# A change to a kernel

A Trainium2 kernel in Tile for eight cores. Each change is traced through the code before it is run; then its result is given, and at the end why.

## The kernel

This version passes the check below.

~~~python
import concourse.bass as bass
import concourse.tile as tile
from concourse import mybir
from concourse.replica_groups import get_cc_xor_peer_info
F32 = mybir.dt.float32
BF = mybir.dt.bfloat16
ALU = mybir.AluOpType
ACT = mybir.ActivationFunctionType
AX = mybir.AxisListType
ALL = ("core_a", "core_b", "hbm")
def input_shard_spec():
    return {"x": (ALL, None, None), "adj": (ALL, None, None)}
def kernel(tc, ins, outs):
    nc = tc.nc
    out = outs[0]
    x, adj = ins["x"], ins["adj"]
    v, s, g, pe = nc.vector, nc.scalar, nc.gpsimd, nc.tensor
    with (
        tc.tile_pool(name="const", bufs=1) as cp,
        tc.tile_pool(name="work", bufs=2) as wp,
        tc.tile_pool(name="small", bufs=2) as sp,
        tc.psum_pool(name="ps", bufs=8) as pp,
    ):
        def bank(shape, dt=F32):
            return pp.tile(shape, dt, tag="b", name="b")
        xs, adjs = [], []
        for n in range(2):
            xs.append(cp.tile([128, 4, 256], BF, name=f"x{n}"))
            adjs.append(cp.tile([128, 4, 512], BF, name=f"adj{n}"))
        w1 = cp.tile([128, 4, 256], BF, name="w1")
        w2 = cp.tile([128, 2, 512], BF, name="w2")
        ew = cp.tile([128, 2, 4, 256], BF, name="ew")
        ow = cp.tile([128, 2, 256], BF, name="ow")
        rw = cp.tile([128, 2, 4], BF, name="rw")
        b1c = cp.tile([128, 4], BF, name="b1c")
        ebc = cp.tile([128, 4, 2], BF, name="ebc")
        gam = cp.tile([128, 512], BF, name="gam")
        bet = cp.tile([128, 512], BF, name="bet")
        b2b = cp.tile([128, 256], BF, name="b2b")
        rbb = cp.tile([128, 4], BF, name="rbb")
        obb = cp.tile([128, 256], BF, name="obb")
        nwb = cp.tile([128, 256], BF, name="nwb")
        def row(name):
            t = ins[name]
            return t[:].rearrange("(o f) -> o f", o=1).partition_broadcast(128)
        g.dma_start(out=xs[0][:], in_=x[0].rearrange("(p j) d -> p j d", j=4))
        for j in range(4):
            nc.sync.dma_start(
                out=adjs[0][:, j, :], in_=adj[0].rearrange("(p j) d -> p j d", j=4)[:, j, :]
            )
        nc.sync.dma_start(out=w1[:], in_=ins["L0_gnn_W1"][:, :].rearrange("(a p) d -> p a d", p=128))
        nc.sync.dma_start(out=w2[:], in_=ins["L0_gnn_W2"][:, :].rearrange("(a p) d -> p a d", p=128))
        ident = cp.tile([128, 128], BF, name="ident")
        v.memset(ident[:], 0.0)
        g.affine_select(
            out=ident[:], in_=ident[:], compare_op=ALU.not_equal, fill=1.0, base=0,
            pattern=[[-1, 128]], channel_multiplier=1,
        )
        onec = cp.tile([128, 1], BF, name="onec")
        v.memset(onec[:], 1.0)
        mhalf = cp.tile([128, 4], F32, name="mhalf")
        v.memset(mhalf[:], -0.5)
        wins0 = cp.tile([128, 4], F32, name="wins0")
        for e in range(4):
            v.memset(wins0[:, e:e + 1], float(e))
        g.dma_start(out=gam[:], in_=row("L0_gnn_gamma"))
        g.dma_start(out=bet[:], in_=row("L0_gnn_beta"))
        nc.sync.dma_start(out=b1c[:], in_=ins["L0_gnn_b1"][:].rearrange("(a p) -> p a", p=128))
        nc.sync.dma_start(out=xs[1][:], in_=x[1].rearrange("(p j) d -> p j d", j=4))
        nc.sync.dma_start(out=adjs[1][:], in_=adj[1].rearrange("(p j) d -> p j d", j=4))
        g.dma_start(out=b2b[:], in_=row("L0_gnn_b2"))
        nc.sync.dma_start(out=rw[:], in_=ins["L0_ffn_router_w"][:, :].rearrange("(a p) e -> p a e", p=128))
        for e in range(4):
            nc.sync.dma_start(out=ew[:, :, e, :], in_=ins["L0_ffn_expert_w"][e].rearrange("(a p) h -> p a h", p=128))
        nc.sync.dma_start(out=ebc[:], in_=ins["L0_ffn_expert_b"][:, :].rearrange("e (a p) -> p e a", p=128))
        nc.sync.dma_start(out=ow[:], in_=ins["L0_ffn_out_w"][:, :].rearrange("(a p) h -> p a h", p=128))
        g.dma_start(out=rbb[:], in_=row("L0_ffn_router_b"))
        g.dma_start(out=obb[:], in_=row("L0_ffn_out_b"))
        g.dma_start(out=nwb[:], in_=row("L0_ffn_norm_w"))
        def rsqrt(dst, src, scale, eps):
            w = dst.shape[-1]
            t = sp.tile([128, w], F32, name="rsq_t")
            g.tensor_scalar(out=t[:], in0=src, scalar1=scale, scalar2=eps, op0=ALU.mult, op1=ALU.add)
            g.tensor_tensor(out=dst, in0=t[:], in1=mhalf[:, :w], op=ALU.pow)
        def layernorm(src, dst, tag):
            st = sp.tile([128, 4, 6], F32, name=f"st_{tag}")
            mv = sp.tile([128, 4, 2], F32, name=f"mv_{tag}")
            rs = sp.tile([128, 4], F32, name=f"rs_{tag}")
            for j in range(4):
                v.bn_stats(out=st[:, j, :], in_=src[:, j, :])
                v.bn_aggr(out=mv[:, j, :], in_=st[:, j, :])
            rsqrt(rs[:], mv[:, :, 1], 1.0, 1e-5)
            for j in range(4):
                v.tensor_scalar(
                    out=dst[:, j, :], in0=src[:, j, :], scalar1=mv[:, j, 0:1], scalar2=rs[:, j:j + 1],
                    op0=ALU.subtract, op1=ALU.mult,
                )
        HT, HB, Gm, dn, dnb, xln, xb = [], [], [], [], [], [], []
        def prep(n):
            ht = wp.tile([128, 4, 512], BF, name="ht")
            hb = wp.tile([128, 4, 512], BF, name="hb")
            cnt = sp.tile([128, 4], F32, name="cnt")
            be = sp.tile([128, 4], F32, name="be")
            wc = sp.tile([128, 4], BF, name="wc")
            for kk in range(2):
                tp = bank([128, 2, 512], BF)
                for k2 in range(2):
                    k = 2 * kk + k2
                    for j in range(4):
                        pe.transpose(
                            out=tp[:, k2, j * 128:(j + 1) * 128],
                            in_=adjs[n][:, j, k * 128:(k + 1) * 128], identity=ident[:],
                        )
                s.copy(out=wc[:, 2 * kk:2 * kk + 2], in_=tp[:, :, 0])
                for k2 in range(2):
                    k = 2 * kk + k2
                    v.tensor_scalar(
                        out=ht[:, k, :], in0=tp[:, k2, :], scalar1=0.0, scalar2=0.0,
                        op0=ALU.not_equal, op1=ALU.add, accum_out=cnt[:, k:k + 1],
                    )
            v.tensor_scalar(out=be[:], in0=cnt[:], scalar1=1.0, scalar2=None, op0=ALU.max)
            v.reciprocal(out=be[:], in_=be[:])
            for k in range(4):
                v.tensor_scalar(out=hb[:, k, :], in0=ht[:, k, :], scalar1=be[:, k:k + 1], scalar2=None, op0=ALU.mult)
            dps = bank([128, 4])
            for j in range(4):
                for k in range(4):
                    pe.matmul(dps[:, j:j + 1], lhsT=ht[:, k, j * 128:(j + 1) * 128], rhs=wc[:, k:k + 1],
                              start=(k == 0), stop=(k == 3))
            d0 = sp.tile([128, 4], F32, name="d0")
            v.tensor_scalar(out=d0[:], in0=dps[:], scalar1=1.2e-38, scalar2=None, op0=ALU.max)
            v.reciprocal(out=d0[:], in_=d0[:])
            dnc = sp.tile([128, 4], F32, name="dnc")
            v.scalar_tensor_tensor(out=dnc[:], in0=dps[:], scalar=0.0, in1=d0[:], op0=ALU.is_gt, op1=ALU.mult)
            dnh = sp.tile([128, 4], BF, name="dnh")
            v.tensor_copy(out=dnh[:], in_=dnc[:])
            dbp = bank([128, 512])
            for j in range(4):
                pe.matmul(dbp[:, j * 128:(j + 1) * 128], lhsT=dnh[:, j:j + 1].to_broadcast([128, 128]), rhs=ident[:],
                          start=True, stop=True)
            db = wp.tile([128, 512], BF, name="db")
            s.copy(out=db[:], in_=dbp[:])
            gs = wp.tile([128, 4, 512], BF, name="gs")
            for i in range(4):
                gp = bank([128, 512 - 128 * i])
                for k in range(4):
                    pe.matmul(gp[:], lhsT=ht[:, k, i * 128:(i + 1) * 128], rhs=hb[:, k, i * 128:512],
                              start=(k == 0), stop=(k == 3))
                if i % 2 == 0:
                    s.copy(out=gs[:, i, i * 128:512], in_=gp[:])
                else:
                    v.tensor_copy(out=gs[:, i, i * 128:512], in_=gp[:])
            lp = bank([128, 6, 128], BF)
            o = 0
            for i in range(1, 4):
                o0 = o
                for j in range(i):
                    pe.transpose(out=lp[:, o, :], in_=gs[:, j, i * 128:(i + 1) * 128], identity=ident[:])
                    o += 1
                v.tensor_copy(out=gs[:, i, 0:i * 128], in_=lp[:, o0:o, :].rearrange("p a b -> p (a b)"))
            HT.append(ht); Gm.append(gs); dn.append(dnc); dnb.append(db)
        def ln1(n):
            xl = wp.tile([128, 4, 256], BF, name="xln")
            layernorm(xs[n], xl, "a")
            xbt = wp.tile([128, 4, 256], BF, name="xb")
            for j in range(4):
                g.tensor_tensor(out=xbt[:, j, :], in0=xs[n][:, j, :], in1=b2b[:], op=ALU.add)
            g.tensor_tensor(out=xbt[:], in0=xbt[:], in1=xl[:], op=ALU.add)
            xln.append(xl); xb.append(xbt)
        w1t = cp.tile([128, 2, 512], BF, name="w1t")
        w2t = cp.tile([128, 4, 256], BF, name="w2t")
        bWb = cp.tile([128, 256], F32, name="bWb")
        def weights():
            tp = bank([128, 2, 512], BF)
            for d in range(2):
                for a in range(4):
                    pe.transpose(out=tp[:, d, a * 128:(a + 1) * 128], in_=w1[:, a, d * 128:(d + 1) * 128],
                                 identity=ident[:])
            s.copy(out=w1t[:], in_=tp[:])
            w2g = cp.tile([128, 2, 512], F32, name="w2g")
            w2b = cp.tile([128, 2, 512], BF, name="w2b")
            sm = cp.tile([128, 2], F32, name="w2sum")
            bw = cp.tile([128, 2], F32, name="w2bw")
            w2c = cp.tile([128, 2, 512], BF, name="w2c")
            for a in range(2):
                v.scalar_tensor_tensor(out=w2g[:, a, :], in0=w2[:, a, :], scalar=1.0, in1=gam[:], op0=ALU.mult,
                                       op1=ALU.mult, accum_out=sm[:, a:a + 1])
                v.scalar_tensor_tensor(out=w2b[:, a, :], in0=w2[:, a, :], scalar=1.0, in1=bet[:], op0=ALU.mult,
                                       op1=ALU.mult, accum_out=bw[:, a:a + 1])
            v.tensor_scalar(out=sm[:], in0=sm[:], scalar1=1.0 / 512, scalar2=None, op0=ALU.mult)
            for a in range(2):
                v.tensor_scalar(out=w2c[:, a, :], in0=w2g[:, a, :], scalar1=sm[:, a:a + 1], scalar2=None,
                                op0=ALU.subtract)
            bwh = cp.tile([128, 2], BF, name="w2bwh")
            v.tensor_copy(out=bwh[:], in_=bw[:])
            tp2 = bank([128, 4, 256], BF)
            for h in range(4):
                for a in range(2):
                    pe.transpose(out=tp2[:, h, a * 128:(a + 1) * 128], in_=w2c[:, a, h * 128:(h + 1) * 128],
                                 identity=ident[:])
            s.copy(out=w2t[:], in_=tp2[:])
            bp = bank([128, 256])
            for a in range(2):
                pe.matmul(bp[:, a * 128:(a + 1) * 128], lhsT=bwh[:, a:a + 1].to_broadcast([128, 128]), rhs=ident[:],
                          start=True, stop=True)
            s.copy(out=bWb[:], in_=bp[:])
        x2s, xfs, xfo, ress = [], [], [], []
        def gnn(n):
            gs, xl = Gm[n], xln[n]
            tt = wp.tile([128, 2, 512], BF, name="tt")
            for d in range(2):
                tps = bank([128, 512])
                for k in range(4):
                    pe.matmul(tps[:], lhsT=xl[:, k, d * 128:(d + 1) * 128], rhs=gs[:, k, :],
                              start=(k == 0), stop=(k == 3))
                v.tensor_tensor(out=tt[:, d, :], in0=tps[:], in1=dnb[n][:], op=ALU.mult)
            rt = wp.tile([128, 4, 512], BF, name="rt")
            sq = wp.tile([128, 4, 512], BF, name="sq")
            for h in range(4):
                zp = bank([128, 512])
                for d in range(2):
                    pe.matmul(zp[:], lhsT=w1t[:, d, h * 128:(h + 1) * 128], rhs=tt[:, d, :],
                              start=(d == 0), stop=(d == 1))
                s.activation(out=rt[:, h, :], in_=zp[:], func=ACT.Relu, bias=b1c[:, h:h + 1])
                v.tensor_tensor(out=sq[:, h, :], in0=rt[:, h, :], in1=rt[:, h, :], op=ALU.mult)
            stp = bank([128, 8])
            for j in range(4):
                for h in range(4):
                    pe.matmul(stp[:, j:j + 1], lhsT=rt[:, h, j * 128:(j + 1) * 128], rhs=onec[:],
                              start=(h == 0), stop=(h == 3))
                for h in range(4):
                    pe.matmul(stp[:, 4 + j:5 + j], lhsT=sq[:, h, j * 128:(j + 1) * 128], rhs=onec[:],
                              start=(h == 0), stop=(h == 3))
            mu = sp.tile([128, 8], F32, name="mu")
            v.tensor_scalar(out=mu[:], in0=stp[:], scalar1=1.0 / 512, scalar2=None, op0=ALU.mult)
            m2 = sp.tile([128, 4], F32, name="m2")
            v.tensor_tensor(out=m2[:], in0=mu[:, 0:4], in1=mu[:, 0:4], op=ALU.mult)
            v.tensor_tensor(out=m2[:], in0=mu[:, 4:8], in1=m2[:], op=ALU.subtract)
            v.tensor_scalar(out=m2[:], in0=m2[:], scalar1=0.0, scalar2=None, op0=ALU.max)
            rs = sp.tile([128, 4], F32, name="rsg")
            rsqrt(rs[:], m2[:], 1.0, 1e-5)
            y0 = wp.tile([128, 4, 256], BF, name="y0")
            for jj in range(2):
                yp = bank([128, 2, 256])
                for j2 in range(2):
                    j = 2 * jj + j2
                    for h in range(4):
                        pe.matmul(yp[:, j2, :], lhsT=rt[:, h, j * 128:(j + 1) * 128], rhs=w2t[:, h, :],
                                  start=(h == 0), stop=(h == 3))
                for j2 in range(2):
                    j = 2 * jj + j2
                    v.scalar_tensor_tensor(out=y0[:, j, :], in0=yp[:, j2, :], scalar=rs[:, j:j + 1], in1=bWb[:],
                                           op0=ALU.mult, op1=ALU.add)
            x2 = wp.tile([128, 4, 256], BF, name="x2")
            for jj in range(2):
                op_ = bank([128, 2, 256])
                for j2 in range(2):
                    j = 2 * jj + j2
                    for k in range(4):
                        pe.matmul(op_[:, j2, :], lhsT=gs[:, k, j * 128:(j + 1) * 128], rhs=y0[:, k, :],
                                  start=(k == 0), stop=(k == 3))
                for j2 in range(2):
                    j = 2 * jj + j2
                    v.scalar_tensor_tensor(out=x2[:, j, :], in0=op_[:, j2, :], scalar=dn[n][:, j:j + 1],
                                           in1=xb[n][:, j, :], op0=ALU.mult, op1=ALU.add)
            x2s.append(x2)
        def ffn(n):
            x2 = x2s[n]
            xf = wp.tile([128, 4, 256], BF, name="xf")
            layernorm(x2, xf, "b")
            xo = wp.tile([128, 4, 256], BF, name="xo")
            for j in range(4):
                g.tensor_tensor(out=xo[:, j, :], in0=xf[:, j, :], in1=obb[:], op=ALU.add)
            tp = bank([128, 2, 512], BF)
            for j in range(4):
                for d in range(2):
                    pe.transpose(out=tp[:, d, j * 128:(j + 1) * 128], in_=xf[:, j, d * 128:(d + 1) * 128],
                                 identity=ident[:])
            xt = wp.tile([128, 2, 512], BF, name="xt")
            s.copy(out=xt[:], in_=tp[:])
            lp = bank([128, 4, 4])
            for j in range(4):
                for d in range(2):
                    pe.matmul(lp[:, j, :], lhsT=xt[:, d, j * 128:(j + 1) * 128], rhs=rw[:, d, :],
                              start=(d == 0), stop=(d == 1))
            L = sp.tile([128, 4, 4], F32, name="L")
            v.tensor_tensor(out=L[:], in0=lp[:], in1=rbb[:].unsqueeze(1).to_broadcast([128, 4, 4]), op=ALU.add)
            w = sp.tile([128, 4, 4], F32, name="wins")
            first = True
            for sh in range(1, 4):
                c = 4 - sh
                gt = sp.tile([128, 4, c], F32, name=f"gt{sh}")
                v.tensor_tensor(out=gt[:], in0=L[:, :, 0:c], in1=L[:, :, sh:4], op=ALU.is_ge)
                if first:
                    base = wins0[:].unsqueeze(1)
                    v.tensor_tensor(out=w[:, :, 0:c], in0=gt[:], in1=base[:, :, 0:c].to_broadcast([128, 4, c]), op=ALU.add)
                    v.memset(w[:, :, 3:4], 3.0)
                    first = False
                else:
                    v.tensor_tensor(out=w[:, :, 0:c], in0=w[:, :, 0:c], in1=gt[:], op=ALU.add)
                v.tensor_tensor(out=w[:, :, sh:4], in0=w[:, :, sh:4], in1=gt[:], op=ALU.subtract)
            sel = sp.tile([128, 4, 4], F32, name="sel")
            v.tensor_scalar(out=sel[:], in0=w[:], scalar1=1.5, scalar2=None, op0=ALU.is_ge)
            sl = sp.tile([128, 4, 4], F32, name="sl")
            v.tensor_tensor(out=sl[:], in0=sel[:], in1=L[:], op=ALU.mult)
            S = sp.tile([128, 4], F32, name="S")
            v.tensor_reduce(out=S[:], in_=sl[:], axis=AX.X, op=ALU.add)
            th = sp.tile([128, 4, 4], F32, name="th")
            v.scalar_tensor_tensor(out=th[:], in0=S[:].unsqueeze(2).to_broadcast([128, 4, 4]), scalar=-0.5, in1=L[:],
                                   op0=ALU.mult, op1=ALU.add)
            s.activation(out=th[:], in_=th[:], func=ACT.Tanh)
            v.tensor_scalar(out=th[:], in0=th[:], scalar1=0.5, scalar2=0.5, op0=ALU.mult, op1=ALU.add)
            mk = sp.tile([128, 4, 4], BF, name="mk")
            v.tensor_tensor(out=mk[:], in0=th[:], in1=sel[:], op=ALU.mult)
            cb = wp.tile([128, 2, 512], BF, name="cb")
            for e in range(4):
                mp = bank([128, 512])
                for j in range(4):
                    pe.matmul(mp[:, j * 128:(j + 1) * 128], lhsT=mk[:, j, e:e + 1].to_broadcast([128, 128]),
                              rhs=ident[:], start=True, stop=True)
                mb = wp.tile([128, 512], BF, name="mb")
                s.copy(out=mb[:], in_=mp[:])
                ht = wp.tile([128, 2, 512], BF, name="hte")
                for hh in range(2):
                    ep = bank([128, 512])
                    for d in range(2):
                        pe.matmul(ep[:], lhsT=ew[:, d, e, hh * 128:(hh + 1) * 128], rhs=xt[:, d, :],
                                  start=(d == 0), stop=(d == 1))
                    s.activation(out=ht[:, hh, :], in_=ep[:], func=ACT.Silu, bias=ebc[:, e, hh:hh + 1])
                mbb = mb[:].unsqueeze(1).to_broadcast([128, 2, 512])
                if e == 0:
                    v.tensor_tensor(out=cb[:], in0=ht[:], in1=mbb, op=ALU.mult)
                else:
                    v.tensor_tensor(out=ht[:], in0=ht[:], in1=mbb, op=ALU.mult)
                    v.tensor_tensor(out=cb[:], in0=cb[:], in1=ht[:], op=ALU.add)
            res = wp.tile([128, 4, 256], BF, name="res")
            y = wp.tile([128, 4, 256], BF, name="y")
            ys = wp.tile([128, 4, 256], BF, name="ys")
            yn = wp.tile([128, 4, 256], BF, name="yn")
            ss = sp.tile([128, 4], F32, name="ss")
            ri = sp.tile([128, 4], F32, name="ri")
            for j in range(4):
                fp = bank([128, 256])
                for hh in range(2):
                    pe.matmul(fp[:], lhsT=cb[:, hh, j * 128:(j + 1) * 128], rhs=ow[:, hh, :],
                              start=(hh == 0), stop=(hh == 1))
                v.tensor_tensor(out=y[:, j, :], in0=fp[:], in1=xo[:, j, :], op=ALU.add)
                s.activation(out=ys[:, j, :], in_=y[:, j, :], func=ACT.Square, accum_out=ss[:, j:j + 1])
                g.tensor_tensor(out=yn[:, j, :], in0=y[:, j, :], in1=nwb[:], op=ALU.mult)
            rsqrt(ri[:], ss[:], 1.0 / 256, 1e-6)
            for j in range(4):
                v.scalar_tensor_tensor(out=res[:, j, :], in0=yn[:, j, :], scalar=ri[:, j:j + 1], in1=x2[:, j, :],
                                       op0=ALU.mult, op1=ALU.add)
            ress.append(res)
        recv = cp.tile([128, 7, 2, 1024], BF, name="recv")
        prep(0)
        ln1(0)
        weights()
        gnn(0)
        prep(1)
        ln1(1)
        ffn(0)
        gnn(1)
        ffn(1)
        Pool, SP = mybir.EngineType.Pool, mybir.EngineType.SP
        with tc.collective(replica_groups=[list(range(8))], shared_outs=[recv[:]], sems=2) as cc:
            for n in range(2):
                for arm in tc.SwitchCoreId([Pool, SP], n=512):
                    r = arm.logical % 8
                    if r == 0:
                        nc.sync.dma_start(out=out[n].rearrange("(p j) d -> p (j d)", j=4), in_=ress[n][:].rearrange("p j d -> p (j d)"))
                        inc = 0
                        for q in range(1, 8):
                            inc += get_cc_xor_peer_info(arm.logical % 128 + q, q, node_id_4=arm.node_id_4).peer_dma_mask.bit_count()
                        cc.wait_entry_barrier(synchronizes=[recv[:]])
                        cc.wait_inc(cc.sems[n], inc, acquire=[recv[:, :, n, :]])
                        for q in range(1, 8):
                            nc.sync.dma_start(out=out[2 * q + n].rearrange("(p j) d -> p (j d)", j=4), in_=recv[:, q - 1, n, :])
                    else:
                        info = get_cc_xor_peer_info(arm.logical % 128, r, node_id_4=arm.node_id_4)
                        cc.remote_dma(
                            recv[:, r - 1, n, :], ress[n][:].rearrange("p j d -> p (j d)"), remote_sem=cc.sems[n],
                            pid=info.peer_pid, routing_id=info.peer_routing_id, dma_engine_mask=info.peer_dma_mask,
                        )
~~~

## The check

Each version is built for the chip and then run in the instruction-level simulator with its race detector on. The run must end, and the outputs must be finite and agree with the reference within bounds. A version can fail by a data race, a semaphore race, a deadlock, NaN or inf, wrong values, a read of memory that it has not written, or a refusal by the build. The simulator fills memory that was never written with NaN and refuses most reads of bytes that still belong to an earlier tile. Tile gives a tile its slot at its first write; tiles of one tag take their slots in the order in which the code first writes them, while other ready work may be reordered; a deadlock over slots is found when the kernel is built.

## Change 1, to the kernel above

~~~diff
--- before.py
+++ after.py
@@ -43,15 +43,29 @@
         def row(name):
             t = ins[name]
             return t[:].rearrange("(o f) -> o f", o=1).partition_broadcast(128)
-        g.dma_start(out=xs[0][:], in_=x[0].rearrange("(p j) d -> p j d", j=4))
-        for j in range(4):
-            nc.sync.dma_start(
-                out=adjs[0][:, j, :], in_=adj[0].rearrange("(p j) d -> p j d", j=4)[:, j, :]
-            )
+        s.preload_act_table_set("silu_and_others")
+        adj0 = adj[0].rearrange("(p j) d -> p j d", j=4)
+        nc.sync.dma_start(out=xs[0][:], in_=x[0].rearrange("(p j) d -> p j d", j=4))
+        for jj in range(2):
+            nc.sync.dma_start(out=adjs[0][:, 2 * jj:2 * jj + 2, :], in_=adj0[:, 2 * jj:2 * jj + 2, :])
         nc.sync.dma_start(out=w1[:], in_=ins["L0_gnn_W1"][:, :].rearrange("(a p) d -> p a d", p=128))
+        nc.sync.dma_start(out=xs[1][:], in_=x[1].rearrange("(p j) d -> p j d", j=4))
+        nc.sync.dma_start(out=adjs[1][:], in_=adj[1].rearrange("(p j) d -> p j d", j=4))
         nc.sync.dma_start(out=w2[:], in_=ins["L0_gnn_W2"][:, :].rearrange("(a p) d -> p a d", p=128))
+        nc.sync.dma_start(out=b1c[:], in_=ins["L0_gnn_b1"][:].rearrange("(a p) -> p a", p=128))
+        nc.sync.dma_start(out=gam[:], in_=row("L0_gnn_gamma"))
+        nc.sync.dma_start(out=bet[:], in_=row("L0_gnn_beta"))
+        nc.sync.dma_start(out=b2b[:], in_=row("L0_gnn_b2"))
+        nc.sync.dma_start(out=rw[:], in_=ins["L0_ffn_router_w"][:, :].rearrange("(a p) e -> p a e", p=128))
+        nc.sync.dma_start(out=rbb[:], in_=row("L0_ffn_router_b"))
+        nc.sync.dma_start(out=ebc[:], in_=ins["L0_ffn_expert_b"][:, :].rearrange("e (a p) -> p e a", p=128))
+        for e in range(4):
+            nc.sync.dma_start(out=ew[:, :, e, :], in_=ins["L0_ffn_expert_w"][e].rearrange("(a p) h -> p a h", p=128))
+        nc.sync.dma_start(out=ow[:], in_=ins["L0_ffn_out_w"][:, :].rearrange("(a p) h -> p a h", p=128))
+        nc.sync.dma_start(out=obb[:], in_=row("L0_ffn_out_b"))
+        nc.sync.dma_start(out=nwb[:], in_=row("L0_ffn_norm_w"))
         ident = cp.tile([128, 128], BF, name="ident")
-        v.memset(ident[:], 0.0)
+        g.memset(ident[:], 0.0)
         g.affine_select(
             out=ident[:], in_=ident[:], compare_op=ALU.not_equal, fill=1.0, base=0,
             pattern=[[-1, 128]], channel_multiplier=1,
@@ -60,68 +74,70 @@
         v.memset(onec[:], 1.0)
         mhalf = cp.tile([128, 4], F32, name="mhalf")
         v.memset(mhalf[:], -0.5)
-        wins0 = cp.tile([128, 4], F32, name="wins0")
-        for e in range(4):
-            v.memset(wins0[:, e:e + 1], float(e))
-        g.dma_start(out=gam[:], in_=row("L0_gnn_gamma"))
-        g.dma_start(out=bet[:], in_=row("L0_gnn_beta"))
-        nc.sync.dma_start(out=b1c[:], in_=ins["L0_gnn_b1"][:].rearrange("(a p) -> p a", p=128))
-        nc.sync.dma_start(out=xs[1][:], in_=x[1].rearrange("(p j) d -> p j d", j=4))
-        nc.sync.dma_start(out=adjs[1][:], in_=adj[1].rearrange("(p j) d -> p j d", j=4))
-        g.dma_start(out=b2b[:], in_=row("L0_gnn_b2"))
-        nc.sync.dma_start(out=rw[:], in_=ins["L0_ffn_router_w"][:, :].rearrange("(a p) e -> p a e", p=128))
-        for e in range(4):
-            nc.sync.dma_start(out=ew[:, :, e, :], in_=ins["L0_ffn_expert_w"][e].rearrange("(a p) h -> p a h", p=128))
-        nc.sync.dma_start(out=ebc[:], in_=ins["L0_ffn_expert_b"][:, :].rearrange("e (a p) -> p e a", p=128))
-        nc.sync.dma_start(out=ow[:], in_=ins["L0_ffn_out_w"][:, :].rearrange("(a p) h -> p a h", p=128))
-        g.dma_start(out=rbb[:], in_=row("L0_ffn_router_b"))
-        g.dma_start(out=obb[:], in_=row("L0_ffn_out_b"))
-        g.dma_start(out=nwb[:], in_=row("L0_ffn_norm_w"))
-        def rsqrt(dst, src, scale, eps):
+        thr = cp.tile([128, 4, 4], F32, name="thr")
+        v.memset(thr[:], 0.0)
+        for i in range(4):
+            v.memset(thr[:, i, i:i + 1], 1.0)
+            if i:
+                v.memset(thr[:, i, 0:i], -1.2e-38)
+        def rsqrt(dst, src, eps, floor=None):
             w = dst.shape[-1]
-            t = sp.tile([128, w], F32, name="rsq_t")
-            g.tensor_scalar(out=t[:], in0=src, scalar1=scale, scalar2=eps, op0=ALU.mult, op1=ALU.add)
+            t = sp.tile([128, w], F32, name=f"rsq_t{w}")
+            if floor is None:
+                g.tensor_scalar(out=t[:], in0=src, scalar1=eps, scalar2=None, op0=ALU.add)
+            else:
+                g.tensor_scalar(out=t[:], in0=src, scalar1=floor, scalar2=eps, op0=ALU.max, op1=ALU.add)
             g.tensor_tensor(out=dst, in0=t[:], in1=mhalf[:, :w], op=ALU.pow)
-        def layernorm(src, dst, tag):
+        def layernorm(src, dst, tag, eng=None):
             st = sp.tile([128, 4, 6], F32, name=f"st_{tag}")
             mv = sp.tile([128, 4, 2], F32, name=f"mv_{tag}")
             rs = sp.tile([128, 4], F32, name=f"rs_{tag}")
-            for j in range(4):
-                v.bn_stats(out=st[:, j, :], in_=src[:, j, :])
-                v.bn_aggr(out=mv[:, j, :], in_=st[:, j, :])
-            rsqrt(rs[:], mv[:, :, 1], 1.0, 1e-5)
-            for j in range(4):
-                v.tensor_scalar(
+            for jj in range(2):
+                for j in (2 * jj, 2 * jj + 1):
+                    v.bn_stats(out=st[:, j, :], in_=src[:, j, :])
+                    v.bn_aggr(out=mv[:, j, :], in_=st[:, j, :])
+                rsqrt(rs[:, 2 * jj:2 * jj + 2], mv[:, 2 * jj:2 * jj + 2, 1], 1e-5)
+            for j in range(4):
+                (eng or v).tensor_scalar(
                     out=dst[:, j, :], in0=src[:, j, :], scalar1=mv[:, j, 0:1], scalar2=rs[:, j:j + 1],
                     op0=ALU.subtract, op1=ALU.mult,
                 )
-        HT, HB, Gm, dn, dnb, xln, xb = [], [], [], [], [], [], []
-        def prep(n):
+        st_ = [dict(), dict()]
+        def prep_h(n):
+            hs = wp.tile([128, 4, 512], BF, name="hs")
+            for j in range(4):
+                v.tensor_scalar(out=hs[:, j, :], in0=adjs[n][:, j, :], scalar1=0.0, scalar2=None, op0=ALU.not_equal)
             ht = wp.tile([128, 4, 512], BF, name="ht")
-            hb = wp.tile([128, 4, 512], BF, name="hb")
-            cnt = sp.tile([128, 4], F32, name="cnt")
-            be = sp.tile([128, 4], F32, name="be")
-            wc = sp.tile([128, 4], BF, name="wc")
+            cps = bank([128, 8])
             for kk in range(2):
                 tp = bank([128, 2, 512], BF)
                 for k2 in range(2):
                     k = 2 * kk + k2
                     for j in range(4):
-                        pe.transpose(
-                            out=tp[:, k2, j * 128:(j + 1) * 128],
-                            in_=adjs[n][:, j, k * 128:(k + 1) * 128], identity=ident[:],
-                        )
-                s.copy(out=wc[:, 2 * kk:2 * kk + 2], in_=tp[:, :, 0])
-                for k2 in range(2):
-                    k = 2 * kk + k2
-                    v.tensor_scalar(
-                        out=ht[:, k, :], in0=tp[:, k2, :], scalar1=0.0, scalar2=0.0,
-                        op0=ALU.not_equal, op1=ALU.add, accum_out=cnt[:, k:k + 1],
-                    )
-            v.tensor_scalar(out=be[:], in0=cnt[:], scalar1=1.0, scalar2=None, op0=ALU.max)
+                        pe.transpose(out=tp[:, k2, j * 128:(j + 1) * 128], in_=hs[:, j, k * 128:(k + 1) * 128],
+                                     identity=ident[:])
+                if kk == 0:
+                    s.copy(out=ht[:, 0:2, :], in_=tp[:])
+                else:
+                    v.tensor_copy(out=ht[:, 2:4, :], in_=tp[:])
+            for k in range(4):
+                for j in range(4):
+                    pe.matmul(cps[:, k:k + 1], lhsT=hs[:, j, k * 128:(k + 1) * 128], rhs=onec[:],
+                              start=(j == 0), stop=(j == 3))
+                pe.matmul(cps[:, 4 + k:5 + k], lhsT=adjs[n][:, 0, k * 128:(k + 1) * 128], rhs=ident[:, 0:1],
+                          start=True, stop=True)
+            be = sp.tile([128, 4], F32, name="be")
+            wc = sp.tile([128, 4], BF, name="wc")
+            v.tensor_scalar(out=be[:], in0=cps[:, 0:4], scalar1=1.0, scalar2=None, op0=ALU.max)
+            v.tensor_copy(out=wc[:], in_=cps[:, 4:8])
             v.reciprocal(out=be[:], in_=be[:])
-            for k in range(4):
-                v.tensor_scalar(out=hb[:, k, :], in0=ht[:, k, :], scalar1=be[:, k:k + 1], scalar2=None, op0=ALU.mult)
+            st_[n].update(hs=hs, ht=ht, be=be, wc=wc)
+        def ln1(n):
+            xl = wp.tile([128, 4, 256], BF, name="xln")
+            layernorm(xs[n], xl, "a")
+            st_[n].update(xl=xl)
+        def deg(n):
+            ht, wc = st_[n]["ht"], st_[n]["wc"]
             dps = bank([128, 4])
             for j in range(4):
                 for k in range(4):
@@ -140,50 +156,46 @@
                           start=True, stop=True)
             db = wp.tile([128, 512], BF, name="db")
             s.copy(out=db[:], in_=dbp[:])
-            gs = wp.tile([128, 4, 512], BF, name="gs")
-            for i in range(4):
-                gp = bank([128, 512 - 128 * i])
-                for k in range(4):
-                    pe.matmul(gp[:], lhsT=ht[:, k, i * 128:(i + 1) * 128], rhs=hb[:, k, i * 128:512],
-                              start=(k == 0), stop=(k == 3))
-                if i % 2 == 0:
-                    s.copy(out=gs[:, i, i * 128:512], in_=gp[:])
-                else:
-                    v.tensor_copy(out=gs[:, i, i * 128:512], in_=gp[:])
-            lp = bank([128, 6, 128], BF)
-            o = 0
-            for i in range(1, 4):
-                o0 = o
-                for j in range(i):
-                    pe.transpose(out=lp[:, o, :], in_=gs[:, j, i * 128:(i + 1) * 128], identity=ident[:])
-                    o += 1
-                v.tensor_copy(out=gs[:, i, 0:i * 128], in_=lp[:, o0:o, :].rearrange("p a b -> p (a b)"))
-            HT.append(ht); Gm.append(gs); dn.append(dnc); dnb.append(db)
-        def ln1(n):
-            xl = wp.tile([128, 4, 256], BF, name="xln")
-            layernorm(xs[n], xl, "a")
+            st_[n].update(dn=dnc, db=db)
+        def xbias(n):
             xbt = wp.tile([128, 4, 256], BF, name="xb")
             for j in range(4):
                 g.tensor_tensor(out=xbt[:, j, :], in0=xs[n][:, j, :], in1=b2b[:], op=ALU.add)
-            g.tensor_tensor(out=xbt[:], in0=xbt[:], in1=xl[:], op=ALU.add)
-            xln.append(xl); xb.append(xbt)
+                g.tensor_tensor(out=xbt[:, j, :], in0=xbt[:, j, :], in1=st_[n]["xl"][:, j, :], op=ALU.add)
+            st_[n].update(xb=xbt)
+        def edges(n, src):
+            hs, be = st_[n]["hs"], st_[n]["be"]
+            ms = wp.tile([128, 4, 256], BF, name="ms")
+            for kk in range(2):
+                mp = bank([128, 2, 256])
+                for k2 in range(2):
+                    k = 2 * kk + k2
+                    for j in range(4):
+                        pe.matmul(mp[:, k2, :], lhsT=hs[:, j, k * 128:(k + 1) * 128], rhs=src[:, j, :],
+                                  start=(j == 0), stop=(j == 3))
+                for k2 in range(2):
+                    k = 2 * kk + k2
+                    s.activation(out=ms[:, k, :], in_=mp[:, k2, :], func=ACT.Copy, scale=be[:, k:k + 1])
+            return ms
         w1t = cp.tile([128, 2, 512], BF, name="w1t")
         w2t = cp.tile([128, 4, 256], BF, name="w2t")
         bWb = cp.tile([128, 256], F32, name="bWb")
-        def weights():
+        def weights1():
             tp = bank([128, 2, 512], BF)
             for d in range(2):
                 for a in range(4):
                     pe.transpose(out=tp[:, d, a * 128:(a + 1) * 128], in_=w1[:, a, d * 128:(d + 1) * 128],
                                  identity=ident[:])
             s.copy(out=w1t[:], in_=tp[:])
+        def weights2():
             w2g = cp.tile([128, 2, 512], F32, name="w2g")
             w2b = cp.tile([128, 2, 512], BF, name="w2b")
             sm = cp.tile([128, 2], F32, name="w2sum")
             bw = cp.tile([128, 2], F32, name="w2bw")
             w2c = cp.tile([128, 2, 512], BF, name="w2c")
+            r512 = 512.0 ** 0.5
             for a in range(2):
-                v.scalar_tensor_tensor(out=w2g[:, a, :], in0=w2[:, a, :], scalar=1.0, in1=gam[:], op0=ALU.mult,
+                v.scalar_tensor_tensor(out=w2g[:, a, :], in0=w2[:, a, :], scalar=r512, in1=gam[:], op0=ALU.mult,
                                        op1=ALU.mult, accum_out=sm[:, a:a + 1])
                 v.scalar_tensor_tensor(out=w2b[:, a, :], in0=w2[:, a, :], scalar=1.0, in1=bet[:], op0=ALU.mult,
                                        op1=ALU.mult, accum_out=bw[:, a:a + 1])
@@ -204,16 +216,21 @@
                 pe.matmul(bp[:, a * 128:(a + 1) * 128], lhsT=bwh[:, a:a + 1].to_broadcast([128, 128]), rhs=ident[:],
                           start=True, stop=True)
             s.copy(out=bWb[:], in_=bp[:])
-        x2s, xfs, xfo, ress = [], [], [], []
-        def gnn(n):
-            gs, xl = Gm[n], xln[n]
+            g.tensor_scalar(out=nwb[:], in0=nwb[:], scalar1=16.0, scalar2=None, op0=ALU.mult)
+        def conv1(n):
+            ht = st_[n]["ht"]
+            ms = edges(n, st_[n]["xl"])
+            deg(n)
             tt = wp.tile([128, 2, 512], BF, name="tt")
             for d in range(2):
                 tps = bank([128, 512])
                 for k in range(4):
-                    pe.matmul(tps[:], lhsT=xl[:, k, d * 128:(d + 1) * 128], rhs=gs[:, k, :],
+                    pe.matmul(tps[:], lhsT=ms[:, k, d * 128:(d + 1) * 128], rhs=ht[:, k, :],
                               start=(k == 0), stop=(k == 3))
-                v.tensor_tensor(out=tt[:, d, :], in0=tps[:], in1=dnb[n][:], op=ALU.mult)
+                v.tensor_tensor(out=tt[:, d, :], in0=tps[:], in1=st_[n]["db"][:], op=ALU.mult)
+            st_[n].update(tt=tt)
+        def hidden(n):
+            tt = st_[n]["tt"]
             rt = wp.tile([128, 4, 512], BF, name="rt")
             sq = wp.tile([128, 4, 512], BF, name="sq")
             for h in range(4):
@@ -228,17 +245,18 @@
                 for h in range(4):
                     pe.matmul(stp[:, j:j + 1], lhsT=rt[:, h, j * 128:(j + 1) * 128], rhs=onec[:],
                               start=(h == 0), stop=(h == 3))
+            for j in range(4):
                 for h in range(4):
                     pe.matmul(stp[:, 4 + j:5 + j], lhsT=sq[:, h, j * 128:(j + 1) * 128], rhs=onec[:],
                               start=(h == 0), stop=(h == 3))
-            mu = sp.tile([128, 8], F32, name="mu")
-            v.tensor_scalar(out=mu[:], in0=stp[:], scalar1=1.0 / 512, scalar2=None, op0=ALU.mult)
+            mu = sp.tile([128, 4], F32, name="mu")
             m2 = sp.tile([128, 4], F32, name="m2")
-            v.tensor_tensor(out=m2[:], in0=mu[:, 0:4], in1=mu[:, 0:4], op=ALU.mult)
-            v.tensor_tensor(out=m2[:], in0=mu[:, 4:8], in1=m2[:], op=ALU.subtract)
-            v.tensor_scalar(out=m2[:], in0=m2[:], scalar1=0.0, scalar2=None, op0=ALU.max)
+            v.tensor_copy(out=mu[:], in_=stp[:, 0:4])
+            v.scalar_tensor_tensor(out=m2[:], in0=mu[:], scalar=-1.0 / 512, in1=mu[:], op0=ALU.mult, op1=ALU.mult)
+            v.tensor_tensor(out=m2[:], in0=stp[:, 4:8], in1=m2[:], op=ALU.add)
             rs = sp.tile([128, 4], F32, name="rsg")
-            rsqrt(rs[:], m2[:], 1.0, 1e-5)
+            for jj in range(2):
+                rsqrt(rs[:, 2 * jj:2 * jj + 2], m2[:, 2 * jj:2 * jj + 2], 512e-5, 0.0)
             y0 = wp.tile([128, 4, 256], BF, name="y0")
             for jj in range(2):
                 yp = bank([128, 2, 256])
@@ -251,33 +269,36 @@
                     j = 2 * jj + j2
                     v.scalar_tensor_tensor(out=y0[:, j, :], in0=yp[:, j2, :], scalar=rs[:, j:j + 1], in1=bWb[:],
                                            op0=ALU.mult, op1=ALU.add)
+            st_[n].update(y0=y0)
+        def conv2(n):
+            ht = st_[n]["ht"]
+            ms = edges(n, st_[n]["y0"])
             x2 = wp.tile([128, 4, 256], BF, name="x2")
             for jj in range(2):
                 op_ = bank([128, 2, 256])
                 for j2 in range(2):
                     j = 2 * jj + j2
                     for k in range(4):
-                        pe.matmul(op_[:, j2, :], lhsT=gs[:, k, j * 128:(j + 1) * 128], rhs=y0[:, k, :],
+                        pe.matmul(op_[:, j2, :], lhsT=ht[:, k, j * 128:(j + 1) * 128], rhs=ms[:, k, :],
                                   start=(k == 0), stop=(k == 3))
                 for j2 in range(2):
                     j = 2 * jj + j2
-                    v.scalar_tensor_tensor(out=x2[:, j, :], in0=op_[:, j2, :], scalar=dn[n][:, j:j + 1],
-                                           in1=xb[n][:, j, :], op0=ALU.mult, op1=ALU.add)
-            x2s.append(x2)
-        def ffn(n):
-            x2 = x2s[n]
+                    v.scalar_tensor_tensor(out=x2[:, j, :], in0=op_[:, j2, :], scalar=st_[n]["dn"][:, j:j + 1],
+                                           in1=st_[n]["xb"][:, j, :], op0=ALU.mult, op1=ALU.add)
+            st_[n].update(x2=x2)
+        def route(n):
+            x2 = st_[n]["x2"]
             xf = wp.tile([128, 4, 256], BF, name="xf")
             layernorm(x2, xf, "b")
-            xo = wp.tile([128, 4, 256], BF, name="xo")
-            for j in range(4):
-                g.tensor_tensor(out=xo[:, j, :], in0=xf[:, j, :], in1=obb[:], op=ALU.add)
             tp = bank([128, 2, 512], BF)
-            for j in range(4):
-                for d in range(2):
-                    pe.transpose(out=tp[:, d, j * 128:(j + 1) * 128], in_=xf[:, j, d * 128:(d + 1) * 128],
-                                 identity=ident[:])
             xt = wp.tile([128, 2, 512], BF, name="xt")
-            s.copy(out=xt[:], in_=tp[:])
+            for jj in range(2):
+                for j in (2 * jj, 2 * jj + 1):
+                    for d in range(2):
+                        pe.transpose(out=tp[:, d, j * 128:(j + 1) * 128], in_=xf[:, j, d * 128:(d + 1) * 128],
+                                     identity=ident[:])
+            for d in range(2):
+                s.copy(out=xt[:, d, :], in_=tp[:, d, :])
             lp = bank([128, 4, 4])
             for j in range(4):
                 for d in range(2):
@@ -285,100 +306,125 @@
                               start=(d == 0), stop=(d == 1))
             L = sp.tile([128, 4, 4], F32, name="L")
             v.tensor_tensor(out=L[:], in0=lp[:], in1=rbb[:].unsqueeze(1).to_broadcast([128, 4, 4]), op=ALU.add)
-            w = sp.tile([128, 4, 4], F32, name="wins")
-            first = True
-            for sh in range(1, 4):
-                c = 4 - sh
-                gt = sp.tile([128, 4, c], F32, name=f"gt{sh}")
-                v.tensor_tensor(out=gt[:], in0=L[:, :, 0:c], in1=L[:, :, sh:4], op=ALU.is_ge)
-                if first:
-                    base = wins0[:].unsqueeze(1)
-                    v.tensor_tensor(out=w[:, :, 0:c], in0=gt[:], in1=base[:, :, 0:c].to_broadcast([128, 4, c]), op=ALU.add)
-                    v.memset(w[:, :, 3:4], 3.0)
-                    first = False
-                else:
-                    v.tensor_tensor(out=w[:, :, 0:c], in0=w[:, :, 0:c], in1=gt[:], op=ALU.add)
-                v.tensor_tensor(out=w[:, :, sh:4], in0=w[:, :, sh:4], in1=gt[:], op=ALU.subtract)
-            sel = sp.tile([128, 4, 4], F32, name="sel")
-            v.tensor_scalar(out=sel[:], in0=w[:], scalar1=1.5, scalar2=None, op0=ALU.is_ge)
+            D = sp.tile([128, 4, 4, 4], F32, name="D")
+            v.tensor_tensor(out=D[:], in0=L[:].unsqueeze(2).to_broadcast([128, 4, 4, 4]),
+                            in1=L[:].unsqueeze(3).to_broadcast([128, 4, 4, 4]), op=ALU.subtract)
+            v.tensor_tensor(out=D[:], in0=D[:], in1=thr[:].unsqueeze(1).to_broadcast([128, 4, 4, 4]), op=ALU.is_gt)
+            rank = sp.tile([128, 4, 4], F32, name="rank")
+            v.tensor_reduce(out=rank[:], in_=D[:], axis=AX.X, op=ALU.add)
             sl = sp.tile([128, 4, 4], F32, name="sl")
-            v.tensor_tensor(out=sl[:], in0=sel[:], in1=L[:], op=ALU.mult)
+            v.scalar_tensor_tensor(out=sl[:], in0=rank[:], scalar=1.5, in1=L[:], op0=ALU.is_lt, op1=ALU.mult)
             S = sp.tile([128, 4], F32, name="S")
             v.tensor_reduce(out=S[:], in_=sl[:], axis=AX.X, op=ALU.add)
             th = sp.tile([128, 4, 4], F32, name="th")
             v.scalar_tensor_tensor(out=th[:], in0=S[:].unsqueeze(2).to_broadcast([128, 4, 4]), scalar=-0.5, in1=L[:],
                                    op0=ALU.mult, op1=ALU.add)
+            sel = sp.tile([128, 4, 4], F32, name="sel")
+            v.tensor_scalar(out=sel[:], in0=rank[:], scalar1=1.5, scalar2=None, op0=ALU.is_lt)
             s.activation(out=th[:], in_=th[:], func=ACT.Tanh)
-            v.tensor_scalar(out=th[:], in0=th[:], scalar1=0.5, scalar2=0.5, op0=ALU.mult, op1=ALU.add)
             mk = sp.tile([128, 4, 4], BF, name="mk")
-            v.tensor_tensor(out=mk[:], in0=th[:], in1=sel[:], op=ALU.mult)
+            v.scalar_tensor_tensor(out=mk[:], in0=th[:], scalar=1.0, in1=sel[:], op0=ALU.add, op1=ALU.mult)
+            st_[n].update(xf=xf, xt=xt, mk=mk)
+        def experts(n):
+            xt, mk = st_[n]["xt"], st_[n]["mk"]
             cb = wp.tile([128, 2, 512], BF, name="cb")
+            hts = []
             for e in range(4):
-                mp = bank([128, 512])
-                for j in range(4):
-                    pe.matmul(mp[:, j * 128:(j + 1) * 128], lhsT=mk[:, j, e:e + 1].to_broadcast([128, 128]),
-                              rhs=ident[:], start=True, stop=True)
-                mb = wp.tile([128, 512], BF, name="mb")
-                s.copy(out=mb[:], in_=mp[:])
-                ht = wp.tile([128, 2, 512], BF, name="hte")
+                ht = wp.tile([128, 2, 512], BF, name=f"hte{e}")
                 for hh in range(2):
                     ep = bank([128, 512])
                     for d in range(2):
                         pe.matmul(ep[:], lhsT=ew[:, d, e, hh * 128:(hh + 1) * 128], rhs=xt[:, d, :],
                                   start=(d == 0), stop=(d == 1))
                     s.activation(out=ht[:, hh, :], in_=ep[:], func=ACT.Silu, bias=ebc[:, e, hh:hh + 1])
+                hts.append(ht)
+                mp = bank([128, 512])
+                for j in range(4):
+                    pe.matmul(mp[:, j * 128:(j + 1) * 128], lhsT=mk[:, j, e:e + 1].to_broadcast([128, 128]),
+                              rhs=ident[:], start=True, stop=True)
+                mb = wp.tile([128, 512], BF, name="mb")
+                s.activation(out=mb[:], in_=mp[:], func=ACT.Copy, scale=0.5)
                 mbb = mb[:].unsqueeze(1).to_broadcast([128, 2, 512])
                 if e == 0:
                     v.tensor_tensor(out=cb[:], in0=ht[:], in1=mbb, op=ALU.mult)
                 else:
                     v.tensor_tensor(out=ht[:], in0=ht[:], in1=mbb, op=ALU.mult)
                     v.tensor_tensor(out=cb[:], in0=cb[:], in1=ht[:], op=ALU.add)
-            res = wp.tile([128, 4, 256], BF, name="res")
-            y = wp.tile([128, 4, 256], BF, name="y")
-            ys = wp.tile([128, 4, 256], BF, name="ys")
-            yn = wp.tile([128, 4, 256], BF, name="yn")
-            ss = sp.tile([128, 4], F32, name="ss")
-            ri = sp.tile([128, 4], F32, name="ri")
-            for j in range(4):
-                fp = bank([128, 256])
-                for hh in range(2):
-                    pe.matmul(fp[:], lhsT=cb[:, hh, j * 128:(j + 1) * 128], rhs=ow[:, hh, :],
-                              start=(hh == 0), stop=(hh == 1))
-                v.tensor_tensor(out=y[:, j, :], in0=fp[:], in1=xo[:, j, :], op=ALU.add)
-                s.activation(out=ys[:, j, :], in_=y[:, j, :], func=ACT.Square, accum_out=ss[:, j:j + 1])
-                g.tensor_tensor(out=yn[:, j, :], in0=y[:, j, :], in1=nwb[:], op=ALU.mult)
-            rsqrt(ri[:], ss[:], 1.0 / 256, 1e-6)
-            for j in range(4):
-                v.scalar_tensor_tensor(out=res[:, j, :], in0=yn[:, j, :], scalar=ri[:, j:j + 1], in1=x2[:, j, :],
-                                       op0=ALU.mult, op1=ALU.add)
-            ress.append(res)
-        recv = cp.tile([128, 7, 2, 1024], BF, name="recv")
-        prep(0)
-        ln1(0)
-        weights()
-        gnn(0)
-        prep(1)
-        ln1(1)
-        ffn(0)
-        gnn(1)
-        ffn(1)
+            st_[n].update(cb=cb)
+        def finish(n):
+            cb, xf, x2 = st_[n]["cb"], st_[n]["xf"], st_[n]["x2"]
+            res = []
+            for jj in range(2):
+                fp = bank([128, 2, 256])
+                pe.matmul(fp[:], lhsT=ident[:], rhs=xf[:, 2 * jj:2 * jj + 2, :], start=True, stop=False)
+                pe.matmul(fp[:], lhsT=ident[:], rhs=obb[:].unsqueeze(1).to_broadcast([128, 2, 256]), start=False, stop=False)
+                for j2 in range(2):
+                    j = 2 * jj + j2
+                    for hh in range(2):
+                        pe.matmul(fp[:, j2, :], lhsT=cb[:, hh, j * 128:(j + 1) * 128], rhs=ow[:, hh, :],
+                                  start=False, stop=(hh == 1 and j2 == 1))
+                r_ = wp.tile([128, 2, 256], BF, name=f"res{jj}")
+                ys = wp.tile([128, 256], BF, name="ys")
+                yn = wp.tile([128, 2, 256], BF, name="yn")
+                ss = sp.tile([128, 2], F32, name="ss")
+                ri = sp.tile([128, 2], F32, name="ri")
+                for j2 in range(2):
+                    s.activation(out=ys[:], in_=fp[:, j2, :], func=ACT.Square, accum_out=ss[:, j2:j2 + 1])
+                rsqrt(ri[:], ss[:], 256e-6)
+                for j2 in range(2):
+                    j = 2 * jj + j2
+                    v.scalar_tensor_tensor(out=yn[:, j2, :], in0=fp[:, j2, :], scalar=ri[:, j2:j2 + 1], in1=nwb[:],
+                                           op0=ALU.mult, op1=ALU.mult)
+                    v.tensor_tensor(out=r_[:, j2, :], in0=yn[:, j2, :], in1=x2[:, j, :], op=ALU.add)
+                res.append(r_)
+            st_[n].update(res=res)
+        recv = cp.tile([128, 4, 7, 512], BF, name="recv")
         Pool, SP = mybir.EngineType.Pool, mybir.EngineType.SP
-        with tc.collective(replica_groups=[list(range(8))], shared_outs=[recv[:]], sems=2) as cc:
-            for n in range(2):
+        with tc.collective(replica_groups=[list(range(8))], shared_outs=[recv[:]], sems=4) as cc:
+            def half(i, jj):
+                return out[i].rearrange("(p j) d -> p (j d)", j=4)[:, 512 * jj:512 * jj + 512]
+            def send(n, jj):
+                slot = 2 * n + jj
+                src = st_[n]["res"][jj][:].rearrange("p j d -> p (j d)")
                 for arm in tc.SwitchCoreId([Pool, SP], n=512):
                     r = arm.logical % 8
                     if r == 0:
-                        nc.sync.dma_start(out=out[n].rearrange("(p j) d -> p (j d)", j=4), in_=ress[n][:].rearrange("p j d -> p (j d)"))
+                        nc.sync.dma_start(out=half(n, jj), in_=src)
                         inc = 0
                         for q in range(1, 8):
                             inc += get_cc_xor_peer_info(arm.logical % 128 + q, q, node_id_4=arm.node_id_4).peer_dma_mask.bit_count()
-                        cc.wait_entry_barrier(synchronizes=[recv[:]])
-                        cc.wait_inc(cc.sems[n], inc, acquire=[recv[:, :, n, :]])
+                        if slot == 0:
+                            cc.wait_entry_barrier(synchronizes=[recv[:]])
+                        cc.wait_inc(cc.sems[slot], inc, acquire=[recv[:, slot, :, :]])
                         for q in range(1, 8):
-                            nc.sync.dma_start(out=out[2 * q + n].rearrange("(p j) d -> p (j d)", j=4), in_=recv[:, q - 1, n, :])
+                            nc.sync.dma_start(out=half(2 * q + n, jj), in_=recv[:, slot, q - 1, :])
                     else:
                         info = get_cc_xor_peer_info(arm.logical % 128, r, node_id_4=arm.node_id_4)
                         cc.remote_dma(
-                            recv[:, r - 1, n, :], ress[n][:].rearrange("p j d -> p (j d)"), remote_sem=cc.sems[n],
+                            recv[:, slot, r - 1, :], src, remote_sem=cc.sems[slot],
                             pid=info.peer_pid, routing_id=info.peer_routing_id, dma_engine_mask=info.peer_dma_mask,
                         )
+            prep_h(0)
+            ln1(0)
+            weights1()
+            conv1(0)
+            xbias(0)
+            prep_h(1)
+            hidden(0)
+            ln1(1)
+            weights2()
+            conv2(0)
+            conv1(1)
+            xbias(1)
+            route(0)
+            hidden(1)
+            experts(0)
+            conv2(1)
+            finish(0)
+            send(0, 0)
+            send(0, 1)
+            route(1)
+            experts(1)
+            finish(1)
+            send(1, 0)
+            send(1, 1)
~~~

### Trace

1. The diff, in order.
- Loads: a table preload is added; all loads go to `nc.sync`, the row broadcasts included; `adjs[0]` arrives in two halves.
- Constants: `ident` is zeroed on gpsimd; `wins0` becomes `thr` [128,4,4].
- `rsqrt` loses its scale, gains `floor`, and uses tag `rsq_t{w}`; `layernorm` calls it per half.
- `prep` becomes `prep_h`/`deg`: new tag `hs` and a counting bank `cps` [128,8]. The Gram matrix `gs` goes, replaced by `edges` (tag `ms`).
- `weights` is split; `w2g` is scaled by sqrt(512), `nwb` by 16.
- `gnn` becomes `conv1`/`hidden`/`conv2`; `ffn` becomes `route`/`experts`/`finish`, with rank tensor `D` and a merged group in `fp`.
- `recv` becomes [128,4,7,512] with four semaphores. All compute calls from `prep_h(0)` on move inside `tc.collective`.

2. Loads. Could a row load moved off gpsimd need a cast, which only SWDGE does? The old code loaded `xs[0]` by gpsimd and `xs[1]` by sync into the same type, and loaded `b1c`, `ebc` and `rw` by sync into BF. So those sources are 2-byte already. The dtypes of gamma, beta, b2, the router and output biases and the norm weight are not printed; their sibling vectors on sync point to the same type. `preload_act_table_set` is a builder call whose body is not printed. Its name does not decide correctness if loads are also placed per activation.

3. `hs` and counts. `hs[p,j,e]` is adj != 0, for node 4p+j. The transposes give `ht[e,k,j*128+p]` in BF into a BF bank of 2*512*2 = 2048 bytes, exactly one bank. The first `cps` group, k=0, is four matmuls into column 0 with start at j=0; then one matmul with start and stop into column 4. Does that start harm column 0? It clears bits over the bank but no data, and column 0's group has finished. k=3 ends in column 7 likewise. Columns 0:4 are edge counts. Column 4+k is `adjs[:,0,...]` transposed times `ident[:,0:1]`, which selects partition 0, j=0: the value the old `tp[:, :, 0]` copied. The values match.

4. `edges`. The old product was ht^T (be * ht) x. Now `ms[e,f]` = be[e] * sum over nodes of hs*src, then `ht` contracts over edges. Contraction partitions match: `hs[:, j, ...]` and `src[:, j, :]` are both indexed by p. `mp` [128,2,256] F32 is one bank; k2=0 finishes before k2=1 starts. The activation scale `be[:, k:k+1]` is an F32 [128,1] operand, which ScalarE takes. Rounding moves from `gs` and `hb` to `ms`, of similar size.

5. Normalisations. `m2` = sumsq - sum^2/512 = 512 var; floor 0, plus 512e-5, to the power -0.5, gives rstd/sqrt(512). `w2g` carries r512, and `sm` accumulates the scaled values, so centring stays consistent. `stp` is the only PSUM input of its `tensor_tensor`; `m2` and `mu` are in SBUF. In `finish`, ss + 256e-6 to -0.5 is the RMS inverse over 16, and `nwb` is multiplied by 16 once, in `weights2()`, called once and before `finish(0)`. `rsqrt` reads no PSUM: `mv` and `ss` and `m2` are SBUF, so gpsimd is legal.

6. Router. `D[j,a,b]` = L[b]-L[a]. `thr` rows: diagonal 1.0, b<a gives -1.2e-38, b>a gives 0. Do ties hold? Equal logits give 0 > -1.2e-38 for the lower index and 0 > 0 false for the higher, so the lower index wins, as the old `is_ge` did. The diagonal 0 > 1 is false. The constant is above the smallest normal magnitude. If L[b] is below L[a], could the difference lie inside that margin? Only for a gap under 1.2e-38, immaterial to these logits. Rank < 1.5 selects two, as wins >= 1.5 did. The operands have three free dimensions at most, matching the three 3-D patterns that the Trainium skill gives for this Vector instruction. `mk` = (tanh+1)*sel, and `mb` has scale 0.5: the same sigmoid.

7. `fp`. The first matmul covers 2*256 = 512 F32 columns with start=True; the obb matmul adds by the identity; then four sub-slice matmuls with start=False. The skill's PSUM page says a matmul without `first_mm` adds where the bit is set, and the first set all 512 columns. The sum is xf+obb+cb*ow, the old y. Stop falls at hh=1, j2=1, the last. ACT `Square` and the VectorE reads of one bank could collide; Tile serialises same-bank pairs of two engines. `ys` is rewritten at j2=1 on the same engine, and nothing reads it.

8. Slots. `ms` has four tiles over two slots: conv1(0), conv2(0), conv1(1), conv2(1). The third waits for `tt` of n=0, already earlier in code. `hs`, `ht`, `xln`, `xb`, `x2` and `xf` have one tile per n, two slots. `res0`/`res1` have two each. `yn`, `ys` and `mb` have consumers before later writers. In `prep_h`, `cps` is made before `tp` but first written after both; eight banks suffice. Space: const about 67 KiB, work about 2*48 KiB, small tiles little; far below 208 KiB.

9. Name order. `deg(n)` runs in `conv1(n)`, so `dn` and `db` precede use. `xbias(0)` precedes `conv2(0)`, `xbias(1)` precedes `conv2(1)`. `weights1()` precedes `hidden(0)`; `weights2()` follows it in the call list! Does `hidden(0)` read `w2t` and `bWb` before they are written? The call list is: conv1(0), xbias(0), prep_h(1), `hidden(0)`, `ln1(1)`, `weights2()`.

10. That must be followed. `hidden` continues past the statistics: its hunk keeps the `yp` matmuls with `rhs=w2t[:, h, :]` and the `y0` write with `in1=bWb[:]`, and `st_[n].update(y0=y0)` comes only after them, before `def conv2`. No second function is defined between. So `hidden(0)` traces a read of `w2t` at h=0 while its only writer, `s.copy(out=w2t[:], in_=tp2[:])`, is traced afterwards in `weights2()`. `bWb` likewise. The old order ran `weights()` before `gnn(0)`.

11. Does Tile reverse this? Dependencies come from the access history in trace order, so the later copy is a write after read, and the `yp` matmul precedes it. `w2t` is in `cp` with bufs=1 and has had no first write, so it has no slot or contents: a read of never-written memory. `hidden(1)` comes later and would be fine.

12. Remaining: four sends use separate semaphores, slots 0 to 3, each recv slice 7*512. `wait_entry_barrier` is called once, at slot 0, ahead of the other waits; peers never wait for core 0's output. No cycle shows in the printed lines.

13. The certain fault on every schedule is step 10: `hidden(0)` reads `w2t` and `bWb` before `weights2()` writes them. It should surface as a read of unwritten memory, at the build or in the simulator; NaN in `y0` is the second-likeliest form, and a build deadlock over the unallocated tile is less likely.

Verdict before the run: it reads memory that it has not written, or goes out of bounds (chance of passing: 3 in 100).

### Result

The version read memory that it had not written, or went out of bounds.

~~~text
concourse.bass_interp.WorkerFailure: Worker process crashed during simulation: 1 (exit code 1), 2 (exit code 1), 3 (exit code 1), 4 (exit code 1), 5 (exit code 1), 6 (exit code 1), 7 (exit code 1), 8 (exit code 1)
Worker 1 raised RuntimeError: Attempt to read data for sbuf tensor w2t_164 (id: 28) accessed memory that's uninitialized
(The other workers' errors are in this exception's `raised`, and on stderr.)
~~~

## Trying a fix

Steps 9 and 10 found this fault. The message names `w2t_164` (id 28), the tile that `hidden(0)` reads before `weights2()` writes it; `bWb` shares the fault. A repair must trace both writers first, so the `weights2()` call moves ahead of `hidden(0)`.

~~~diff
--- before.py
+++ after.py
@@ -411,7 +411,7 @@
             xbias(0)
             prep_h(1)
+            weights2()
             hidden(0)
             ln1(1)
-            weights2()
             conv2(0)
             conv1(1)
~~~

With `weights2()` traced first, the `yp` matmuls and the `y0` writes depend on the copies into `w2t` and `bWb`. It needs only loads and `ident`, adds no tile, and its two banks are emptied by copies, so no slot cycle appears. What remains is what the crash may have hidden: values from the merged group in `fp`, a router choice changed by rounding, or a race in the four sends with a single `wait_entry_barrier`. Chance of passing: 84 in 100.

The patched version passed the check.

The run confirms the call order as the fault in the simulator; the patched version was not run on a chip. Moving one call cures it and keeps both halves of the split. It gives up only the placing of the W2 fold behind `hidden(0)` and `ln1(1)`. Splitting `hidden` before `y0` and calling that tail after `weights2()` would serve too (not run). None of the risks in the forecast showed.

## Why change 1 failed

The deciding rule is that Tile's dependencies follow the access history in trace order: a write traced after a read is held behind it and cannot supply it. Before the change `weights()` stood ahead of `gnn(0)`, so the copies into both tiles were producers that the reads waited for.

By the code a chip would be harmed too: the n=0 matmuls would use whatever bytes lay in `w2t`, giving wrong `y0`, `x2` and outputs (not run).

The trace in hindsight. The forecast was right, and by the real cause: step 9 raised the call order and step 10 decided it.

The message names a placed SBUF tensor whose bytes were uninitialised.

The result settles step 13's doubt: the build finished, no slot deadlock came, and the simulator stopped at the read before any NaN was reported.

Step 2 rested on unprinted dtypes of the row inputs and on the unprinted body of `preload_act_table_set`; the patched version keeps both and passes. Step 8 is false in one word: it gives `ys` consumers, but nothing reads `ys`, as step 7 says; the slot reuse is safe either way. The run of the patched version showed no second fault. The deciding recounts of steps 3, 6, 7 and 12 hold: `cps` groups, rank below 1.5 selecting two, 512 columns of `fp`, four `recv` slots.

To carry over. When a setup function is split and its parts are rescheduled among other calls, list for each tile it writes the first call whose body reads it, down to that body's last lines, and check that the writer is called earlier, because Tile takes a read traced before the write as coming first.
